# A change to a kernel

A Trainium2 kernel in raw Bass. Each change is traced through the code before it is run; then its result is given, and at the end why.

## The inputs

The reference program's inputs, by name, type and shape:

~~~text
L0_attn_x: float32 [4, 512, 128]
L0_attn_wq: float32 [1024, 128]
L0_attn_bq: float32 [1024]
L0_attn_wk: float32 [1024, 128]
L0_attn_bk: float32 [1024]
L0_attn_wv: float32 [1024, 128]
L0_attn_bv: float32 [1024]
L0_attn_wo: float32 [128, 1024]
L0_attn_bo: float32 [128]
L0_ffn_keys: float32 [16, 128]
L0_ffn_w1: float32 [16, 512, 128]
L0_ffn_b1: float32 [16, 512]
L0_ffn_w2: float32 [16, 128, 512]
L0_ffn_b2: float32 [16, 128]
L0_ffn_rw: float32 [16, 128]
L0_ffn_rb: float32 [16]
L0_c: float32 [4, 128]
L0_wmod: float32 [128, 768]
~~~

## The kernel

This version passes the check below. Parts that the changes do not touch are left out, as marked.

~~~python
import concourse.bass as bass
from concourse import mybir
from contextlib import ExitStack
B, S, E = 4, 512, 128
H, DH = 16, 64
HP = H * DH // 128
TOK = B * S
QT = S // 128
NX, F, TOPK = 16, 512, 4
FT = F // 128
UNITS = HP * B
STEPS = UNITS * QT
WS = 16.0
SCORE_SCALE = DH ** -0.5
INV = 256.0
EPS = 1e-5
NEG = -1.0e30
LAG = 3
ROUND = float(3 * 2 ** 22)
PHASES = [17, 16, 46]
FROM = [0, 17, 33]
BLOCKS = sum(PHASES)
FIRST_HALF = FROM[2] + 47 - PHASES[0]
PAGES = S * B // 128
REGION = (PAGES + 1) * 128
SPARE = NX + PHASES[2]
ROWS = B * S * TOPK
PT_BLOCKS = 3 * (QT - 1) + QT
RX, XT, YR, GR, W1R, W2R = 12, 4, 32, 4, 3, 4
ROW = 2 * E + 4 * NX
REC1, REC = F + FT, 2 * F + FT
FLAG = 2
def slot_a(u, i):
    b, hp = divmod(u, HP)
    if i == 0:
        return ("q", u + 2) if u + 2 < UNITS else None
    if i == 1:
        return ("n", u - 2) if u >= 2 else None
    if i == 2:
        return ("k", u + 2) if u + 2 < UNITS else None
    if hp == 1:
        return ("wo", b - 1, 1) if b else ("bvwo",)
    if hp == 5:
        return ("wo", b, 0)
    if b + 1 < B:
        return {0: None, 2: ("v", b + 1, 0), 3: ("v", b + 1, 1), 4: ("v", b + 1, 2),
                6: ("v", b + 1, 3), 7: ("v", b + 1, 4)}[hp]
    return None
def slot_b(u, i):
    b, hp = divmod(u, HP)
    if i == 2 and b + 1 < B and hp in (3, 4, 6):
        return ("v", b + 1, {3: 5, 4: 6, 6: 7}[hp])
    if i == 0 and hp == 1 and b + 1 < B:
        return ("ln1", b + 1)
    if i == 0 and b and hp in (4, 5):
        return ({4: "ln2", 5: "logit"}[hp], b - 1)
    if i == 1 and b and hp == 6:
        return ("count", b - 1)
    if i == 0 and b == 0 and hp == 4:
        return ("logc",)
    if i == 0 and b == B - 1 and hp == 1:
        return ("table", 0)
    return None
LN_ORDER = [(1, 0), (1, 1), (1, 2), (2, 0), (1, 3), (2, 1), (2, 2), (2, 3)]
LN_AT = {key: n + 1 for n, key in enumerate(LN_ORDER)}
TAIL = {2: ("n", UNITS - 1), 4: ("wo", B - 1, 1), 6: ("table", 1), 11: ("ln2", B - 1), 13: ("logit", B - 1),
        16: ("count", B - 1), 21: ("table", 2)}
SENDS = {B - 2: [n for n in range(2 * HP + 1)], B - 1: [0, 1, 2, 3, 4, 6, 7, 9, 10, 12, 13, 15, 16, 16, 16, 16, 18]}
SENDS_LATER = [2, 8, 10, 12, 16]
GIVEN_FIRST = 6
ADD_UP = [71, 73, 75, 77]
BY_POOL = 3
LAST_ORDER = [0, 5, 1, 2, 6, 3, 7, 4]
def middle_counts():
    order = [("q", 0), ("k", 0), ("q", 1), ("k", 1)]
    for u in range(UNITS):
        for i in range(QT):
            order += [job for job in (slot_a(u, i), slot_b(u, i)) if job]
    order.append(("n", UNITS - 2))
    order += [TAIL[n] for n in sorted(TAIL)]
    at, done, total = {}, {}, 0
    for n, job in enumerate(order):
        total += 2 if job[0] == "ln2" else 1
        at[job], done[job] = n + 1, total
    return order, at, done
def adaln_block(nc, x, c_t, wmod, w_qkv, b_qk, bv_t, wo_t, bo_rows, keys_t, rw_t, rb_row, w12, b2,
                cos_sin, future, identity, tri, numbers, blank, dummies, out):
    f32, f16, bf16, u32 = mybir.dt.float32, mybir.dt.float16, mybir.dt.bfloat16, mybir.dt.uint32
    ALU = mybir.AluOpType
    ACT = mybir.ActivationFunctionType
    AX = mybir.AxisListType
    ds = bass.ds
    JOBS, JOB_AT, JOB_DONE = middle_counts()
    with ExitStack() as ctx:
        def sb(name, shape, dt=f32):
            return ctx.enter_context(nc.sbuf_tensor(name, shape, dt))
        def sem(name):
            return ctx.enter_context(nc.semaphore(name))
        b2_flat = nc.dram_tensor("b2_flat", (2, NX, E), f16).ap()
        xg = nc.dram_tensor("xg", (NX * REGION + PHASES[2] * 128, ROW // 2), u32).ap()
        xg_pages = xg.rearrange("(n p) e -> n p e", p=128)
        yk = nc.dram_tensor("yk", (ROWS + SPARE * 128, E), f32).ap()
# ... lines 103 to 112 left out
        at = [NX * 2 * REC]
        def early(cols, dt=f32):
            words = cols if dt == f16 else 2 * cols
            at[0] -= words
            part = fw_flat[:, at[0]:at[0] + words]
            return part if dt == f16 else part.bitcast(dt)
        w_raw = early(3 * 1024)
        future_raw = early(128)
        bv_wide = early(HP * 128).rearrange("p (g e) -> p g e", g=HP)
        wm = early(6 * 128).rearrange("p (m e) -> p m e", m=6)
        silu_b = early(B * 128).rearrange("p (b e) -> p b e", b=B)
        b2_raw = early(E)[0:NX, :]
        b2_hl = early(2 * E, f16)[0:NX, :].rearrange("x (n e) -> x n e", n=2)
        EARLY_EXPERT = at[0] // (2 * REC)
        gate_a = sb("gate_a", [128, B, E])
        gate_b = sb("gate_b", [128, B, E])
        scale_b = sb("scale_b", [128, B, E])
        shift_b = sb("shift_b", [128, B, E])
        ident = sb("ident", [128, 128])
        ident_b = sb("ident_b", [128, 128], bf16)
        future_b = sb("future_b", [128, 128], bf16)
        rope = sb("rope", [128, 2, S])
        bqk = sb("bqk", [128, 2, HP])
        bv_col = sb("bv_col", [128, HP])
        bo_b = sb("bo_b", [128, E])
        c_col = sb("c_col", [128, B])
        c_tmp = sb("c_tmp", [128, B])
        silu_c = sb("silu_c", [128, B])
        mod_t = sb("mod_t", [128, 2, B])
        stats = sb("stats", [128, QT, 6])
        mv = sb("mv", [128, QT, 2])
        var_e = sb("var_e", [128, QT])
        rstd = sb("rstd", [128, QT])
# ... lines 146 to 156 left out
        p_sb = [[sb(f"p_sb{i}{a}", [128, (i + 1) * 128]) for a in range(2)] for i in range(QT)]
        pt_all = sb("pt_all", [128, 2, PT_BLOCKS, 128])
        pt_sb = [pt_all[:, a, :, :] for a in range(2)]
        row_max = [sb(f"row_max{v}", [128, 2 * QT]) for v in range(2)]
        row_sum = [sb(f"row_sum{v}", [128, 2 * QT]) for v in range(2)]
        row_inv = sb("row_inv", [128, 2 * QT])
        inv_parts = sb("inv_parts", [128, 2, 2 * QT], f16)
        ident_h = sb("ident_h", [128, 128], f16)
        waited = sb("waited", [128, 2])
        ot = sb("ot", [128, 4, S])
        stage = sb("stage", [128, REC1])
        k_t = sb("k_t", [128, NX])
        k_w = sb("k_w", [128, NX])
        rw_sb = sb("rw_sb", [128, NX])
        k_neg = sb("k_neg", [128, NX])
        ones = sb("ones", [128, 128])
        minus = sb("minus", [128, NX])
        rb_sb = sb("rb_sb", [1, NX])
        logit_c = sb("logit_c", [128, NX])
        tri_sb = sb("tri_sb", [128, 128], f16)
        ones_h = sb("ones_h", [128, 128], f16)
        num = sb("num", [128, 3 * NX + QT * TOPK + 2 * NX + 2])
        logit = sb("logit", [128, QT, NX])
# ... lines 180 to 206 left out
        def late(cols, dt=f32):
            words = cols if dt == f32 else cols // 2
            part = vo[0][:, :, :, :].rearrange("p g i d -> p (g i d)")[:, end[0]:end[0] + words]
            end[0] += words
            return part if dt == f32 else part.bitcast(dt)
# ... lines 212 to 226 left out
        bank = [ctx.enter_context(nc.psum_tensor(f"bank{n}", [128, 512], f32)) for n in range(2)]
        turned = ctx.enter_context(nc.psum_tensor("turned", [128, 2, 512], f32))
        bank += [turned[:, n, :] for n in range(2)]
        pair = [ctx.enter_context(nc.psum_tensor(f"pair{n}", [128, 2, 512], f32)) for n in range(2)]
        bank += [pair[n // 2][:, n % 2, :] for n in range(4)]
        ld_c, ld_wm, ld_k, ld_b, ld_bv = sem("ld_c"), sem("ld_wm"), sem("ld_k"), sem("ld_b"), sem("ld_bv")
        ld_wv, ld_wqk, ld_wo = sem("ld_wv"), sem("ld_wqk"), sem("ld_wo")
        ld_x = [sem(f"ld_x{b}") for b in range(B)]
        consts, cleared, bias_scaled, masks_here = (sem(n) for n in (
            "consts", "cleared", "bias_scaled", "masks_here"))
# ... lines 237 to 243 left out
        mid_ready, mid_free = sem("mid_ready"), sem("mid_free")
# ... lines 245 to 247 left out
        score_mm, maxed, exp_done, pt_mm, pt_a, pt_b, pv_mm, o_inv, o_ev, inverted, inv_high = (sem(n) for n in (
            "score_mm", "maxed", "exp_done", "pt_mm", "pt_a", "pt_b", "pv_mm", "o_inv", "o_ev", "inverted", "inv_high"))
# ... lines 250 to 252 left out
        keys_done, shifted, top_exp, w4_ready, taken_ready, slots_ready, owner_ready, found_ready = (sem(n) for n in (
            "keys_done", "shifted", "top_exp", "w4_ready", "taken_ready", "slots_ready", "owner_ready", "found_ready"))
# ... lines 255 to 265 left out
        def copies_by_dve(steps):
            return steps - (steps + QT - 1) // QT
        def h_hi(b):
            return hb[:, b, 0:S]
        def h_lo(b):
            return hb[:, b, S:2 * S]
        def rows_of(b):
            return hb[:, b, :].rearrange("p (t e) -> p t e", t=QT)
        def early_parts_used(engine):
            engine.wait_ge(split_lo, 3)
            engine.wait_ge(b2_out, 16)
            engine.wait_ge(wide_mm, 4)
            engine.wait_ge(mid_free, JOB_DONE[("bvwo",)])
            engine.wait_ge(masks_here, 3)
        block = ctx.enter_context(nc.Block())
        @block.sync
        def _(sp):
            def load_x(b):
                sp.dma_start(x_tok[:, b * QT:(b + 1) * QT, :],
                             x[b * S:(b + 1) * S, :].rearrange("(t p) e -> p t e", p=128)).then_inc(ld_x[b], 16)
            sp.dma_start(c_col[:, :], c_t).then_inc(ld_c, 16)
            load_x(0)
            sp.dma_start(ident[:, :], identity).then_inc(ld_wm, 16)
            sp.dma_start(wm, wmod.rearrange("p (m e) -> p m e", m=6)).then_inc(ld_wm, 16)
            sp.dma_start(w_raw[:, 0:2048], w_qkv[:, 0:2048]).then_inc(ld_wqk, 16)
            sp.dma_start(rope[:, :, :], cos_sin).then_inc(ld_b, 16)
            sp.dma_start(bqk[:, :, :], b_qk).then_inc(ld_b, 16)
            sp.dma_start(w_raw[:, 2048:3072], w_qkv[:, 2048:3072]).then_inc(ld_wv, 16)
            sp.dma_start(future_raw, future).then_inc(ld_b, 16)
            sp.dma_start(bv_col[:, :], bv_t).then_inc(ld_bv, 16)
            sp.dma_start(bo_b[:, :], bo_rows).then_inc(ld_bv, 16)
            sp.dma_start(wo_sb[:, :], wo_t).then_inc(ld_wo, 16)
            load_x(1)
            sp.dma_start(k_t[:, :], keys_t).then_inc(ld_k, 16)
            sp.dma_start(rw_sb[:, :], rw_t).then_inc(ld_k, 16)
            sp.dma_start(rb_sb[:, :], rb_row).then_inc(ld_k, 16)
            sp.dma_start(tri_sb[:, :], tri).then_inc(ld_k, 16)
            sp.dma_start(num[:, :], numbers).then_inc(ld_k, 16)
            sp.dma_start(b2_raw[:, :], b2).then_inc(ld_k, 16)
            sp.dma_start(stage[:, 0:F], w12[0, :, 0:F]).then_inc(fw_ld, 16)
            def clear(part):
                rows = slice(NX * REGION + part * 6 * 128, NX * REGION + min(part * 6 + 6, PHASES[2]) * 128)
                sp.dma_start(xg[rows, :], dummies[rows.start - NX * REGION:rows.stop - NX * REGION, :]).then_inc(cleared, 16)
            def swap(u, m):
                sp.wait_ge(mid_free, JOB_DONE[("qk"[m], u)])
                for p in range(2):
                    sp.dma_start(rot_s[m][p:128:2, :], raw[m][1 - p:128:2, :]).then_inc(swapped[m], 16)
# ... lines 313 to 350 left out
            def fill(e):
                row = sp.value_load(fill_at[0:1, e:e + 1], min_val=0, max_val=NX * REGION - 128)
                sp.dma_start(xg[ds(row, 128), :], blank).then_inc(filled, 16)
            def load_rows(half, n):
                if n == LAST_ORDER[0]:
                    for s in range(YR):
                        sp.wait_ge(given[s], 16 * len(range(s, (FIRST_HALF, BLOCKS)[half], YR)))
                if half:
                    sp.wait_ge(fin[0], n + 1)
                sp.dma_start(y_sel[n], yk[(half * 2 * QT + n) * 512:(half * 2 * QT + n + 1) * 512, :].rearrange("(p k) e -> p k e", k=TOPK)).then_inc(picked[n], 16)
            def store_tile(g, n):
                t = g * 2 * QT + n
                if g and n >= 2 * QT - BY_POOL:
                    sp.wait_ge(fin_pool, n - 2 * QT + BY_POOL + 1)
                else:
                    sp.wait_ge(fin[g], n + 1)
                sp.dma_start(out[t * 128:(t + 1) * 128, :], x_tok[:, t, :]).then_inc(stored, 16)
# ... lines 368 to 384 left out
        def _(pe):
            mm = nc.tensor.matmul
            def three(dst, a_hi, a_lo, b_hi, b_lo):
                mm(dst, a_hi, b_hi, start=True, stop=False)
                mm(dst, a_hi, b_lo, start=False, stop=False)
                return mm(dst, a_lo, b_hi, start=False, stop=True)
            def take_bank(job):
                n = JOB_AT[job] - 1
                if n:
                    pe.wait_ge(mid_free, JOB_DONE[JOBS[n - 1]])
                else:
                    pe.wait_ge(mod_ev, 1)
# ... lines 397 to 409 left out
            def project(u, m):
                job = ("qk"[m], u)
                b, hp = divmod(u, HP)
                take_bank(job)
                if job == ("q", 0):
                    pe.wait_ge(ln_lo, 1)
                if u == 0:
                    pe.wait_ge(split_lo, m + 1)
                cols = slice(hp * 128, hp * 128 + 128)
                three(bank[0][:, :], w_hi[:, m, cols], w_lo[:, m, cols], h_hi(b), h_lo(b)).then_inc(mid_ready, 1)
            def v_product(b, k, dst):
                t, part = divmod(k, 2)
                toks = slice(t * 128, (t + 1) * 128)
                cols = slice(part * 512, part * 512 + 512)
                return three(dst, h_hi(b)[:, toks], h_lo(b)[:, toks], w_hi[:, 2, cols], w_lo[:, 2, cols])
            def first_values(k):
                if k == 0:
                    pe.wait_ge(split_lo, 3)
                if 2 <= k < 6:
                    pe.wait_ge(wide_ev, k - 1)
                if k == 1:
                    pe.wait_ge(ln_f32, 1)
                if k == 7:
                    pe.wait_ge(v0_a, 1)
                v_product(0, k, bank[(7, 5, 1, 2, 3, 4, 6, 7)[k]][:, :]).then_inc(v0_mm, 1)
# ... lines 435 to 440 left out
            def job_on_pe(job):
                kind = job[0]
                if kind in ("q", "k"):
                    project(job[1], "qk".index(kind))
                    return
                take_bank(job)
                if kind == "n":
                    pe.wait_ge(o_inv, job[1] + 1)
                    for i in range(QT):
                        for part in range(2):
                            for a in range(2):
                                last = mm(bank[0][a * 64:a * 64 + 64, i * 128:(i + 1) * 128],
                                          inv_parts[:, part, 2 * i + a:2 * i + a + 1].broadcast_to([128, DH]),
                                          ident_h[:, :], start=part == 0, stop=part == 1, skip_group_check=True)
                elif kind == "ln1":
                    pe.wait_ge(ln_xn, job[1] + 1)
                    for t in range(QT):
                        last = nc.tensor.transpose(bank[0][:, t * 128:(t + 1) * 128], tok_f32[:, t, :], ident[:, :])
                elif kind == "v":
                    if job[2] == 0:
# ... lines 461 to 464 left out
                    pe.wait_ge(ld_wo, 16)
                    for hp in range(HP):
                        last = mm(bank[0][:, 0:E], bv_wide[:, hp, :], wo_sb[:, hp * E:(hp + 1) * E],
                                  start=hp == 0, stop=hp == HP - 1)
                elif kind == "logc":
                    pe.wait_ge(keys_done, 2)
                    mm(bank[0][:, 0:NX], ones[:, :], k_neg[:, :], start=True, stop=False)
                    last = mm(bank[0][:, 0:NX], ones[0:1, :], rb_sb[0:1, :], start=False, stop=True)
                elif kind == "wo":
                    b, part = job[1:]
                    heads = range(part * 4, part * 4 + 4)
                    pe.wait_ge(o_ev, b * HP + part * 4 + 4)
                    for i in range(QT):
                        toks = slice(i * 128, (i + 1) * 128)
# ... lines 479 to 485 left out
                elif kind == "logit":
                    pe.wait_ge(mid_free, JOB_DONE[("ln2", job[1])])
                    for t in range(QT):
                        toks = slice(t * 128, (t + 1) * 128)
# ... lines 490 to 508 left out
            def scores(u, i):
                g = u * QT + i
                if i == 0:
                    pe.wait_ge(rot_sum, u * 2 + 2)
                if g >= 2:
                    pe.wait_ge(exp_done, 2 * g - 2)
                elif g == 0:
                    pe.wait_ge(v0_a, 4)
                    pe.wait_ge(v0_v, 4)
                    pe.wait_ge(masks_here, 3)
                n = (i + 1) * 128
                for a in range(2):
                    rows = slice(a * 64, a * 64 + 64)
                    mm(pair[i % 2][:, a, 0:n], qk[rows, u % 2, 0, i * 128:(i + 1) * 128], qk[rows, u % 2, 1, 0:n],
                       start=True, stop=False, skip_group_check=True)
                for a in range(2):
                    last = mm(pair[i % 2][:, a, n - 128:n], ident_b[:, :], future_b[:, :], start=False, stop=True, skip_group_check=True)
                last.then_inc(score_mm, 1)
            def transposes(g):
                i = g % QT
                for a in range(2):
                    pe.wait_ge(exp_done, g * 2 + a + 1)
                    if g and (a == 0 or i == 1):
                        pe.wait_ge(pt_a, g)
                    elif g:
                        pe.wait_ge(pt_b, copies_by_dve(g))
                    for j in range(i + 1):
                        last = nc.tensor.transpose(bank[2 + a][:, j * 128:(j + 1) * 128],
                                                   p_sb[i][a][:, j * 128:(j + 1) * 128], ident[:, :])
                    last.then_inc(pt_mm, 1)
# ... lines 539 to 553 left out
            def turn(J):
                pe.wait_ge(ld_rows[J % RX], 16 * (J // RX + 1))
                if J >= 2:
                    pe.wait_ge((xt_a, xt_v)[J % 2], J // 2)
                else:
                    pe.wait_ge(exp_done, 2 * STEPS)
                for h in range(2):
                    last = mm(bank[6 + J % 2][:, h * E:(h + 1) * E], rows_in[J % RX][:, h * E:(h + 1) * E], ident_h[:, :],
                              start=True, stop=True, skip_group_check=True)
                last.then_inc(tr_mm, 1)
            def up(J):
                pe.wait_ge(expert_here, J + 1)
                pe.wait_ge((xt_a, xt_v)[J % 2], J // 2 + 1)
                if J >= 2:
                    pe.wait_ge(gelu_done, (J - 1) * FT)
                for f in range(FT):
                    cols = slice(f * 128, (f + 1) * 128)
                    last = three(bank[4 + J % 2][:, cols], w1_now[J % W1R][:, 0, cols], w1_now[J % W1R][:, 1, cols],
                                 xt[J % XT][:, 0, :], xt[J % XT][:, 1, :])
                last.then_inc(up_mm, 1)
            def down(J):
# ... lines 575 to 578 left out
                if J in FROM:
                    pe.wait_ge(mid_free, JOB_DONE[("table", FROM.index(J))])
                if J == 0:
                    pe.wait_ge(b2_here, 16)
# ... lines 583 to 589 left out
            for g in range(STEPS + QT):
                u, i = divmod(g, QT)
                if u < UNITS:
                    scores(u, i)
                    if slot_a(u, i):
                        job_on_pe(slot_a(u, i))
                elif i == 1:
                    job_on_pe(("n", UNITS - 2))
                if g == STEPS + 3:
                    up(0)
                    turn(2)
                if i == 3 and u:
                    values(u - 1)
                if 0 <= g - LAG < STEPS:
                    transposes(g - LAG)
                if u < UNITS and slot_b(u, i):
                    job_on_pe(slot_b(u, i))
                if g == STEPS + 2:
                    turn(0)
                    turn(1)
            for J in range(1, BLOCKS + FLAG):
                if J in TAIL:
                    job_on_pe(TAIL[J])
                if J < BLOCKS:
# ... lines 614 to 619 left out
        def _(act):
            A = nc.scalar.activation
            act.wait_ge(ld_c, 16)
            A(c_tmp[:, :], c_col[:, :], ACT.Exp, scale=-1.0).then_inc(silu_e, 1)
            def split_qkv(m):
                act.wait_ge((ld_wqk, ld_wqk, ld_wv)[m], 16)
                A(w_hi[:, m, :], w_raw[:, m * 1024:(m + 1) * 1024], ACT.Copy, scale=WS).then_inc(split_hi, 1)
            def ln_round(b):
                if b:
                    act.wait_ge(mid_free, JOB_DONE[("ln1", b)])
                else:
                    act.wait_ge(ln_f32, 1)
                A(h_hi(b), h_f32, ACT.Copy).then_inc(ln_hi, 1)
            def unscale(u, m):
                n = 2 * u + m
                if n >= 2:
                    act.wait_ge(rot_sum, n - 1)
                elif n == 0:
                    act.wait_ge(bias_scaled, 1)
                act.wait_ge(mid_ready, JOB_AT[("qk"[m], u)])
                A(raw[m][:, :], bank[0][:, :], ACT.Identity, bias=bqk[:, m, u % HP:u % HP + 1],
                  scale=(-SCORE_SCALE / WS, 1.0 / WS)[m]).then_inc(mid_free, 1)
            def v_out(b, k, src):
                t, part = divmod(k, 2)
                return vo[b % 2][:, part * 4:part * 4 + 4, t, :], src.rearrange("p (g d) -> p g d", g=4)
# ... lines 645 to 653 left out
            def first_values(k):
                act.wait_ge(v0_mm, k + 1)
                dst, src = v_out(0, k, bank[(7, 5, 1, 2, 3, 4, 6, 7)[k]][:, :])
                A(dst, src, ACT.Copy, scale=1.0 / WS).then_inc(v0_a, 1)
# ... lines 658 to 667 left out
            def exps(u, i):
                n = (i + 1) * 128
                act.wait_ge(maxed, u * QT + i + 1)
                if u:
                    act.wait_ge(pt_mm, 2 * ((u - 1) * QT + i + 1))
                for a in range(2):
                    k = 2 * i + a
                    A(p_sb[i][a][:, 0:n], pair[i % 2][:, a, 0:n], ACT.Exp, bias=row_max[u % 2][:, k:k + 1], scale=-1.0,
                      accum_out=row_sum[u % 2][:, k:k + 1]).then_inc(exp_done, 1)
            def evacuate(g):
                i = g % QT
                act.wait_ge(pt_mm, g * 2 + (2 if i == 0 else 1))
                if i == 0:
                    A(pt_all[:, :, 0, :], turned[:, :, 0:128], ACT.Copy).then_inc(pt_a, 1)
                    return
                A(pt_sb[0][:, i:4 * i + 1:3, :], bank[2][:, 0:(i + 1) * 128].rearrange("p (j k) -> p j k", k=128), ACT.Copy).then_inc(pt_a, 1)
            def job_on_act(job):
                kind = job[0]
                if kind in ("q", "k"):
                    unscale(job[1], "qk".index(kind))
                elif kind == "n":
                    act.wait_ge(mid_ready, JOB_AT[job])
                    A(ot[:, job[1] % 4, :], bank[0][:, :], ACT.Copy).then_inc(mid_free, 1)
                elif kind == "v" and job[2] < 5:
                    act.wait_ge(mid_ready, JOB_AT[job])
                    dst, src = v_out(job[1], job[2], bank[0][:, :])
                    A(dst, src, ACT.Copy, scale=1.0 / WS).then_inc(mid_free, 1)
                elif kind == "ln2":
                    act.wait_ge(mid_ready, JOB_AT[job])
                    act.wait_ge(ln_lo, min(B, job[1] + 3))
                    A(h_f32, bank[0][:, :], ACT.Copy).then_inc(mid_free, 1)
                    A(mid[:, :], bank[0][:, :], ACT.Square).then_inc(mid_free, 1)
            def row_round(b):
                act.wait_ge(tok_ready, b + 1)
                A(rows_of(b)[:, :, 0:E], tok_f32, ACT.Copy).then_inc(row_hi, 1)
            def top_exps(b):
                act.wait_ge(shifted, b + 1)
                A(w4[:, b, :, :], w4[:, b, :, :], ACT.Exp).then_inc(top_exp, 1)
            def expert_high(e):
                act.wait_ge(fw_ld, 16 * (e + 1))
                if e == EARLY_EXPERT:
                    early_parts_used(act)
                A(fw[:, e, 0:F], stage[:, 0:F], ACT.Copy, scale=WS).then_inc(fw_hi, 1)
            def gelu(J):
                if J == 0:
                    act.wait_ge(score_mm, STEPS)
                if J >= GR:
                    act.wait_ge(down_mm, J - GR + 1)
                act.wait_ge(up_mm, J + 1)
                for f in range(FT):
                    cols = slice(f * 128, (f + 1) * 128)
                    A(g_f32[J % GR][:, cols], bank[4 + J % 2][:, cols], ACT.Gelu, bias=b1_now[J % W1R][:, f:f + 1],
                      scale=1.0 / WS).then_inc(gelu_done, 1)
            def take_turned(J):
                act.wait_ge(tr_mm, J + 1)
                if J >= XT:
                    act.wait_ge(up_mm, J - XT + 1)
                elif J == 0:
                    act.wait_ge(o_ev, 3 * HP)
                A(xt[J % XT], bank[6][:, 0:2 * E].rearrange("p (h t) -> p h t", h=2), ACT.Copy, scale=INV).then_inc(xt_a, 1)
            def output_rows(J):
                act.wait_ge(down_mm, J + 1)
                act.wait_ge(pair_here, J + 1)
                if J >= YR:
                    act.wait_ge(given[J % YR], 16 * (J // YR))
                elif J == 0:
                    act.wait_ge(pv_mm, UNITS)
                A(y_sb[J % YR], bank[2 + J % 2][:, 0:E], ACT.Copy, scale=pair_of[:, J, 1:2]).then_inc(y_ev, 1)
            for g in range(STEPS + QT):
                u, i = divmod(g, QT)
# ... lines 738 to 741 left out
                if i % 2 and u < UNITS:
                    exps(u, i)
                if 0 <= g - LAG < STEPS:
                    evacuate(g - LAG)
                if i % 2 == 0 and u < UNITS:
                    exps(u, i)
                if g == STEPS + 2:
                    take_turned(0)
                if u >= UNITS:
                    continue
                if i == 3 and u % 2 == 0:
                    expert_high(u // 2)
                if b + 1 < B and hp == 1 and i == 1:
                    ln_round(b + 1)
                if b == 0 and hp == 6 and i == 0:
                    act.wait_ge(ld_k, 16 * 6)
                    A(b2_hl[:, 0, :], b2_raw[:, :], ACT.Copy, scale=WS).then_inc(b2_hi_done, 1)
                if b and hp == 3 and i == 2:
                    row_round(b - 1)
                if b and hp == 5 and i == 3:
                    top_exps(b - 1)
                if slot_b(u, i):
                    job_on_act(slot_b(u, i))
            for J in range(BLOCKS + FLAG):
                if J in TAIL:
                    job_on_act(TAIL[J])
                if J < BLOCKS:
                    gelu(J)
                if J + 2 < BLOCKS and J % 2 == 0:
                    take_turned(J + 2)
# ... lines 772 to 778 left out
        def _(dve):
            own = [0]
            def step(ins):
                own[0] += 1
                ins.then_inc(dve_own, 1)
                dve.wait_ge(dve_own, own[0])
            def settle(count):
                own[0] += count
                dve.wait_ge(dve_own, own[0])
            v = nc.vector
            v.memset(ones[:, :], 1.0).then_inc(consts, 1)
            v.memset(half[:, :], -0.5).then_inc(consts, 1)
            dve.wait_ge(ld_c, 16)
            dve.wait_ge(silu_e, 1)
            step(v.tensor_scalar_add(c_tmp[:, :], c_tmp[:, :], 1.0))
            step(v.reciprocal(c_tmp[:, :], c_tmp[:, :]))
            step(v.tensor_tensor(silu_c[:, :], c_col[:, :], c_tmp[:, :], ALU.mult))
            v.tensor_copy(silu_b, silu_c[:, :].unsqueeze(2).broadcast_to([128, B, 128])).then_inc(silu_v, 1)
            def statistics(b):
                for t in range(QT):
                    v.bn_stats(stats[:, t, :], x_tok[:, b * QT + t, :]).then_inc(dve_own, 1)
                settle(QT)
                for t in range(QT):
                    v.bn_aggr(mv[:, t, :], stats[:, t, :]).then_inc(dve_own, 1)
                settle(QT)
                v.tensor_scalar_add(var_e[:, :], mv[:, :, 1], EPS).then_inc(ln_var, 1)
            def normalise(ln, b):
                dve.wait_ge(ln_rstd, LN_AT[(ln, b)])
                for t in range(QT):
                    last = v.tensor_scalar(tok_f32[:, t, :], x_tok[:, b * QT + t, :], mv[:, t, 0:1], rstd[:, t:t + 1],
                                           ALU.subtract, ALU.mult)
                last.then_inc((ln_xn, tok_norm)[ln - 1], 1)
            def modulate(b, src):
                v.tensor_scalar(h_f32, src, mod_t[:, 1, b:b + 1], mod_t[:, 0, b:b + 1], ALU.mult, ALU.add).then_inc(ln_f32, 1)
            def qkv_low(m):
                dve.wait_ge(split_hi, m + 1)
                v.scalar_tensor_tensor(w_lo[:, m, :], w_raw[:, m * 1024:(m + 1) * 1024], WS, w_hi[:, m, :],
                                       ALU.mult, ALU.subtract).then_inc(split_lo, 1)
            dve.wait_ge(ld_x[0], 16)
            statistics(0)
# ... lines 819 to 835 left out
            def sine(u, m):
                dve.wait_ge(swapped[m], 32 * (u + 1))
                v.tensor_tensor(rot_s[m][:, :], rot_s[m][:, :], rope[:, 1, :], ALU.mult).then_inc(sin_done, 1)
            def v_out(b, k, src):
                t, part = divmod(k, 2)
                return vo[b % 2][:, part * 4:part * 4 + 4, t, :], src.rearrange("p (g d) -> p g d", g=4)
            def first_values(k):
                dve.wait_ge(v0_mm, k + 1)
                dst, src = v_out(0, k, bank[(7, 5, 1, 2, 3, 4, 6, 7)[k]][:, :])
                v.tensor_scalar(dst, src, 1.0 / WS, None, ALU.mult).then_inc(v0_v, 1)
# ... lines 846 to 856 left out
            def take_max(u, i):
                dve.wait_ge(score_mm, u * QT + i + 1)
                v.tensor_reduce(row_max[u % 2][:, 2 * i:2 * i + 2], pair[i % 2][:, :, 0:(i + 1) * 128],
                                axis=AX.X, op=ALU.min).then_inc(maxed, 1)
            def evacuate(g):
                i = g % QT
                if i == 0:
                    return
                dve.wait_ge(pt_mm, g * 2 + 2)
                v.tensor_copy(pt_sb[1][:, i:4 * i + 1:3, :], bank[3][:, 0:(i + 1) * 128].rearrange("p (j k) -> p j k", k=128)).then_inc(pt_b, 1)
            def invert(u):
                dve.wait_ge(exp_done, u * 8 + 8)
                if u:
                    dve.wait_ge(o_inv, u)
                v.reciprocal(row_inv[:, :], row_sum[u % 2][:, :]).then_inc(inverted, 1)
            def keep_size(n, part):
                gate, sign = (gate_a, gate_b)[n][:, :, :], mid[:, :].rearrange("p (b e) -> p b e", b=B)
                if part == 0:
                    step(v.tensor_scalar(sign, gate, 0.0, 2.0, ALU.is_ge, ALU.mult))
                elif part == 1:
                    step(v.scalar_tensor_tensor(gate, gate, -1.0, gate, ALU.mult, ALU.max))
                elif part == 2:
                    step(v.tensor_scalar_max(gate, gate, 0.25))
                else:
                    v.scalar_tensor_tensor(gate, sign, -1.0, gate, ALU.add, ALU.mult).then_inc(gates_kept, 1)
# ... lines 882 to 914 left out
            def take_logits(b):
                dve.wait_ge(mid_ready, JOB_AT[("logit", b)])
                v.tensor_tensor(logit[:, :, :], bank[0][:, 0:QT * NX].rearrange("p (t x) -> p t x", t=QT),
                                logit_c[:, :].unsqueeze(1).broadcast_to([128, QT, NX]), ALU.add).then_inc(mid_free, 1)
# ... lines 919 to 967 left out
            def ranks(b):
                dve.wait_ge(mid_ready, JOB_AT[("count", b)])
                if b:
                    step(v.tensor_copy(count[:, b, :], bank[0][:, QT * NX:(QT + 1) * NX]))
                if b == B - 1:
                    v.tensor_tensor(fill_at[0:1, :], count[0:1, b, :], num[0:1, NX:2 * NX], ALU.add).then_inc(fill_ready, 1)
                v.tensor_tensor(rank[:, :, :], bank[0][:, 0:QT * NX].rearrange("p (t x) -> p t x", t=QT),
                                num[:, NX:2 * NX].unsqueeze(1).broadcast_to([128, QT, NX]), ALU.add).then_inc(mid_free, 1)
                dve.wait_ge(mid_free, JOB_DONE[("count", b)])
            def slots_of(b, part):
                each = [128, QT, TOPK, NX]
                if part == 0:
                    step(v.tensor_tensor(onehot[:, :, :, :], onehot[:, :, :, :],
                                         rank[:, :, :].unsqueeze(2).broadcast_to(each), ALU.mult))
                else:
                    step(v.tensor_reduce(slot_f[:, :, :], onehot[:, :, :, :], axis=AX.X, op=ALU.add))
                    v.tensor_copy(slot[:, b, :, :], slot_f[:, :, :]).then_inc(slots_ready, 1)
            def whole(dst, counts, shift):
                step(v.tensor_scalar(dst, counts, 1.0 / 128, shift / 128, ALU.mult, ALU.add))
                step(v.tensor_scalar_add(dst, dst, ROUND))
                step(v.tensor_scalar_add(dst, dst, -ROUND))
# ... lines 989 to 1028 left out
            def take_table(phase):
                n, j = PHASES[phase], FROM[phase]
                at_16 = num[0:2 * NX, 5 * NX + QT * TOPK + 1:5 * NX + QT * TOPK + 2]
                dve.wait_ge(mid_ready, JOB_AT[("table", phase)])
                v.tensor_copy(owner[0:1, 0, j:j + n], bank[0][0:1, 0:n]).then_inc(owner_ready, 1)
                v.tensor_copy(owner[0:1, 1, j:j + n], bank[0][0:1, 64:64 + n]).then_inc(owner_ready, 1)
                v.tensor_scalar(hot[:, j:j + n], bank[0][0:2 * NX, 0:n], at_16, 1.0 / WS, ALU.is_equal, ALU.mult).then_inc(mid_free, 1)
            def prepare(hp, i):
                if hp == 0 and i == 3:
                    dve.wait_ge(ld_bv, 32)
                    v.tensor_copy(bv_wide, bv_col[:, :].unsqueeze(2).broadcast_to([128, HP, 128])).then_inc(bv_here, 1)
                if hp == 1 and i == 0:
                    dve.wait_ge(ld_k, 16 * 6)
                    v.scalar_tensor_tensor(k_w[:, :], k_t[:, :], 2.0, rw_sb[:, :], ALU.mult, ALU.add).then_inc(keys_done, 1)
                    v.scalar_tensor_tensor(k_neg[:, :], k_t[:, :], -1.0, k_t[:, :], ALU.mult, ALU.mult).then_inc(keys_done, 1)
                if hp == 2 and i == 0:
                    dve.wait_ge(wide_ev, 4)
                if hp in (2, 3) and i % 2 == 0:
                    keep_size(0, (hp - 2) * 2 + i // 2)
                if hp == 4:
                    keep_size(1, i)
                if hp == 7 and i == 0:
                    dve.wait_ge(b2_hi_done, 1)
                    v.scalar_tensor_tensor(b2_hl[:, 1, :], b2_raw[:, :], WS, b2_hl[:, 0, :], ALU.mult, ALU.subtract).then_inc(b2_split, 1)
            def follow(b, hp, i):
                at = (hp, i)
# ... lines 1055 to 1097 left out
            def take_turned(J):
                dve.wait_ge(tr_mm, J + 1)
                if J >= XT:
                    dve.wait_ge(up_mm, J - XT + 1)
                elif J == 1:
                    dve.wait_ge(o_ev, 3 * HP)
                v.tensor_scalar(xt[J % XT], bank[7][:, 0:2 * E].rearrange("p (h t) -> p h t", h=2), INV, None, ALU.mult).then_inc(xt_v, 1)
# ... lines 1105 to 1146 left out
            def add_up(half, n):
                t = half * 2 * QT + n
                dve.wait_ge(gates_kept, 2)
                dve.wait_ge(picked[n], 16 * (half + 1))
                total = mid[:, n % 4 * E:(n % 4 + 1) * E]
                step(v.tensor_reduce(total, y_sel[n].rearrange("p k e -> p e k"), axis=AX.X, op=ALU.add))
                step(v.tensor_tensor(total, total, gate_b[:, t // QT, :], ALU.mult))
                v.tensor_tensor(x_tok[:, t, :], x_tok[:, t, :], total, ALU.add).then_inc(fin[half], 1)
# ... lines 1155 to 1202 left out
        def _(pool):
            g = nc.gpsimd
            own = [0]
            def step(ins):
                own[0] += 1
                ins.then_inc(pool_own, 1)
                pool.wait_ge(pool_own, own[0])
            def rsqrt(ln, b):
                pool.wait_ge(consts, 2)
                pool.wait_ge(ln_var, LN_AT[(ln, b)])
                g.tensor_tensor(rstd[:, :], var_e[:, :], half[:, :], ALU.pow).then_inc(ln_rstd, 1)
            def rotated(u, m):
                n = 2 * u + m
                pool.wait_ge(swapped[m], 32 * (u + 1))
                g.tensor_tensor(raw[m][:, :], raw[m][:, :], rope[:, 0, :], ALU.mult).then_inc(cos_done, 1)
                if u >= 2:
                    pool.wait_ge(score_mm, (u - 1) * QT)
                pool.wait_ge(cos_done, n + 1)
                pool.wait_ge(sin_done, n + 1)
                g.tensor_tensor(qk[:, u % 2, m, :], raw[m][:, :], rot_s[m][:, :], ALU.add).then_inc(rot_sum, 1)
            def inverse_parts(u):
                pool.wait_ge(inverted, u + 1)
                if u:
                    pool.wait_ge(mid_ready, JOB_AT[("n", u - 1)])
                g.tensor_scalar(inv_parts[:, 0, :], row_inv[:, :], INV, None, ALU.mult).then_inc(inv_high, 1)
                pool.wait_ge(inv_high, 2 * u + 1)
                g.tensor_scalar(row_inv[:, :], row_inv[:, :], INV, None, ALU.mult).then_inc(inv_high, 1)
                pool.wait_ge(inv_high, 2 * u + 2)
                g.tensor_tensor(inv_parts[:, 1, :], row_inv[:, :], inv_parts[:, 0, :], ALU.subtract).then_inc(o_inv, 1)
            def tokens_low(b):
                pool.wait_ge(ln_hi, b + 1)
                g.tensor_tensor(h_lo(b), h_f32, h_hi(b), ALU.subtract).then_inc(ln_lo, 1)
            every = [128, QT, E]
            def add_attention(b):
                pool.wait_ge(gates_kept, 1)
                pool.wait_ge(mid_free, JOB_DONE[("wo", b, 1)])
                part = mid[:, :].rearrange("p (t e) -> p t e", t=QT)
                tiles = x_tok[:, b * QT:(b + 1) * QT, :]
                g.tensor_tensor(part, part, gate_a[:, b, :].unsqueeze(1).broadcast_to(every), ALU.mult).then_inc(gated, 1)
                pool.wait_ge(gated, b + 1)
                g.tensor_tensor(tiles, tiles, part, ALU.add).then_inc(added, 1)
            def scale_tokens(b):
                pool.wait_ge(wide_ev, 4)
                pool.wait_ge(tok_norm, b + 1)
                g.tensor_tensor(tok_f32, tok_f32, scale_b[:, b, :].unsqueeze(1).broadcast_to(every), ALU.mult).then_inc(tok_scaled, 1)
                pool.wait_ge(tok_scaled, b + 1)
                g.tensor_tensor(tok_f32, tok_f32, shift_b[:, b, :].unsqueeze(1).broadcast_to(every), ALU.add).then_inc(tok_ready, 1)
            def rows_low(b):
                pool.wait_ge(row_hi, b + 1)
                g.tensor_tensor(rows_of(b)[:, :, E:2 * E], tok_f32, rows_of(b)[:, :, 0:E], ALU.subtract).then_inc(row_lo, 1)
            def send(b, tile, k):
                if k == 0 and tile == 0:
                    pool.wait_ge(slots_ready, b + 1)
                    pool.wait_ge(row_lo, b + 1)
                    pool.wait_ge(w4_ready, b + 1)
                g.indirect_dma_start(out=xg, out_offset=bass.IndirectOffsetOnAxis(ap=slot[:, b, tile, k:k + 1], axis=0),
                                     in_=hb_words[:, b, tile * (ROW // 2):(tile + 1) * (ROW // 2)], in_offset=None).then_inc(scattered[b], 16)
            def sends(b, some):
                for n in some:
                    send(b, n // TOPK, n % TOPK)
            def give(J):
                pool.wait_ge(row_here, J // 2 + 1)
                pool.wait_ge(y_ev, J + 1)
                g.indirect_dma_start(out=yk, out_offset=bass.IndirectOffsetOnAxis(ap=row_of[:, J:J + 1], axis=0),
                                     in_=y_sb[J % YR], in_offset=None).then_inc(given[J % YR], 16)
            def add_up(n):
                t = 2 * QT + n
                total, two = tmp[:, 0, 0:E], tmp[:, 1, 0:2 * E].rearrange("p (k e) -> p k e", k=2)
                pool.wait_ge(picked[n], 32)
                step(g.tensor_tensor(two, y_sel[n][:, 0:2, :], y_sel[n][:, 2:4, :], ALU.add))
                step(g.tensor_tensor(total, two[:, 0, :], two[:, 1, :], ALU.add))
                step(g.tensor_tensor(total, total, gate_b[:, t // QT, :], ALU.mult))
                g.tensor_tensor(x_tok[:, t, :], x_tok[:, t, :], total, ALU.add).then_inc(fin_pool, 1)
# ... lines 1276 to 1318 left out
_OUTS = [((TOK, E), 'float32')]
def kernel(**inputs):
# ... lines 1321 to 1323 left out
    def arr(name):
        return np.asarray(inputs[name])
    wq, wk, wv = arr("L0_attn_wq"), arr("L0_attn_wk"), arr("L0_attn_wv")
    bq, bk = arr("L0_attn_bq"), arr("L0_attn_bk")
    laid = {
# ... lines 1329 to 1338 left out
        "rb_row": arr("L0_ffn_rb").reshape(1, NX),
        "w12": np.concatenate([
            arr("L0_ffn_w1").transpose(0, 2, 1),
            arr("L0_ffn_b1").reshape(NX, FT, 128).transpose(0, 2, 1),
            arr("L0_ffn_w2").transpose(0, 2, 1).reshape(NX, FT, 128, E).transpose(0, 2, 1, 3).reshape(NX, 128, FT * E)], axis=2),
        "b2": arr("L0_ffn_b2"),
        "tri": np.triu(np.ones((128, 128), np.float16), 1),
        "numbers": np.concatenate([
            np.broadcast_to(np.concatenate([np.arange(NX), np.arange(NX) * REGION, np.arange(NX) * (PAGES + 1)]), (128, 3 * NX)),
            np.arange(S * TOPK).reshape(QT, 128, TOPK).transpose(1, 0, 2).reshape(128, -1),
            np.broadcast_to(np.concatenate([np.ones(NX - 1), [1 - NX], np.ones(NX - 1), [0]]), (128, 2 * NX)),
            np.arange(128)[:, None], np.arange(128)[:, None] % NX], axis=1).astype(np.float32),
        "blank": np.concatenate([np.zeros((128, E)), np.stack([ROWS + np.arange(NX)[None, :] * 128 + np.arange(128)[:, None],
# ... lines 1352 to 1359 left out
    table = np.stack([np.cos(angle), np.sin(angle) * sign], axis=1)
# ... lines 1361 to 1366 left out
    for name, a in laid.items():
        a = np.ascontiguousarray(a)
        arrays[f"in_{name}"] = a
        aps[name] = nc.dram_tensor(f"in_{name}", a.shape, mybir.dt.from_np(a.dtype), kind="ExternalInput").ap()
    out = nc.dram_tensor("out_0", (TOK, E), mybir.dt.float32, kind="ExternalOutput").ap()
# ... lines 1372 to 1375 left out
~~~

## The check

Each version is built for the chip and then run in the instruction-level simulator with its race detector on. The run must end, and the outputs must be finite and agree with the reference within bounds. A version can fail by a data race, a semaphore race, a deadlock, NaN or inf, wrong values, a read of memory that it has not written, or a refusal by the build. The simulator fills memory that was never written with NaN and refuses most reads of bytes that still belong to an earlier tile.

## Change 1, to the kernel above

~~~diff
--- before.py
+++ after.py
@@ -61,9 +61,11 @@
     if i == 0 and b == B - 1 and hp == 1:
         return ("table", 0)
     return None
+def slot_c(u, i):
+    return ("t", u - 2) if i == 0 and u >= 2 else None
 LN_ORDER = [(1, 0), (1, 1), (1, 2), (2, 0), (1, 3), (2, 1), (2, 2), (2, 3)]
 LN_AT = {key: n + 1 for n, key in enumerate(LN_ORDER)}
-TAIL = {2: ("n", UNITS - 1), 4: ("wo", B - 1, 1), 6: ("table", 1), 11: ("ln2", B - 1), 13: ("logit", B - 1),
+TAIL = {1: ("t", UNITS - 1), 2: ("n", UNITS - 1), 4: ("wo", B - 1, 1), 6: ("table", 1), 11: ("ln2", B - 1), 13: ("logit", B - 1),
         16: ("count", B - 1), 21: ("table", 2)}
 SENDS = {B - 2: [n for n in range(2 * HP + 1)], B - 1: [0, 1, 2, 3, 4, 6, 7, 9, 10, 12, 13, 15, 16, 16, 16, 16, 18]}
 SENDS_LATER = [2, 8, 10, 12, 16]
@@ -75,8 +77,8 @@
     order = [("q", 0), ("k", 0), ("q", 1), ("k", 1)]
     for u in range(UNITS):
         for i in range(QT):
-            order += [job for job in (slot_a(u, i), slot_b(u, i)) if job]
-    order.append(("n", UNITS - 2))
+            order += [job for job in (slot_a(u, i), slot_b(u, i), slot_c(u, i)) if job]
+    order += [("t", UNITS - 2), ("n", UNITS - 2)]
     order += [TAIL[n] for n in sorted(TAIL)]
     at, done, total = {}, {}, 0
     for n, job in enumerate(order):
@@ -84,7 +86,7 @@
         at[job], done[job] = n + 1, total
     return order, at, done
 def adaln_block(nc, x, c_t, wmod, w_qkv, b_qk, bv_t, wo_t, bo_rows, keys_t, rw_t, rb_row, w12, b2,
-                cos_sin, future, identity, tri, numbers, blank, dummies, out):
+                cos_sin, future, identity, tri, pick, numbers, blank, dummies, out):
     f32, f16, bf16, u32 = mybir.dt.float32, mybir.dt.float16, mybir.dt.bfloat16, mybir.dt.uint32
     ALU = mybir.AluOpType
     ACT = mybir.ActivationFunctionType
@@ -123,6 +125,7 @@
         silu_b = early(B * 128).rearrange("p (b e) -> p b e", b=B)
         b2_raw = early(E)[0:NX, :]
         b2_hl = early(2 * E, f16)[0:NX, :].rearrange("x (n e) -> x n e", n=2)
+        bv_col, c_col, c_tmp = early(HP), early(B), early(B)
         EARLY_EXPERT = at[0] // (2 * REC)
         gate_a = sb("gate_a", [128, B, E])
         gate_b = sb("gate_b", [128, B, E])
@@ -133,10 +136,7 @@
         future_b = sb("future_b", [128, 128], bf16)
         rope = sb("rope", [128, 2, S])
         bqk = sb("bqk", [128, 2, HP])
-        bv_col = sb("bv_col", [128, HP])
         bo_b = sb("bo_b", [128, E])
-        c_col = sb("c_col", [128, B])
-        c_tmp = sb("c_tmp", [128, B])
         silu_c = sb("silu_c", [128, B])
         mod_t = sb("mod_t", [128, 2, B])
         stats = sb("stats", [128, QT, 6])
@@ -160,9 +160,10 @@
         row_max = [sb(f"row_max{v}", [128, 2 * QT]) for v in range(2)]
         row_sum = [sb(f"row_sum{v}", [128, 2 * QT]) for v in range(2)]
         row_inv = sb("row_inv", [128, 2 * QT])
-        inv_parts = sb("inv_parts", [128, 2, 2 * QT], f16)
+        inv_parts = sb("inv_parts", [128, QT, 32], f16)
+        inv_turned = sb("inv_turned", [128, 128], f16)
+        pick_sb = sb("pick_sb", [128, 128], f16)
         ident_h = sb("ident_h", [128, 128], f16)
-        waited = sb("waited", [128, 2])
         ot = sb("ot", [128, 4, S])
         stage = sb("stage", [128, REC1])
         k_t = sb("k_t", [128, NX])
@@ -300,6 +301,7 @@
             sp.dma_start(rw_sb[:, :], rw_t).then_inc(ld_k, 16)
             sp.dma_start(rb_sb[:, :], rb_row).then_inc(ld_k, 16)
             sp.dma_start(tri_sb[:, :], tri).then_inc(ld_k, 16)
+            sp.dma_start(pick_sb[:, :], pick).then_inc(ld_k, 16)
             sp.dma_start(num[:, :], numbers).then_inc(ld_k, 16)
             sp.dma_start(b2_raw[:, :], b2).then_inc(ld_k, 16)
             sp.dma_start(stage[:, 0:F], w12[0, :, 0:F]).then_inc(fw_ld, 16)
@@ -445,13 +447,16 @@
                     return
                 take_bank(job)
                 if kind == "n":
+                    if job[1] == 0:
+                        pe.wait_ge(ld_k, 16 * 7)
+                    for i in range(QT):
+                        rows = slice(i * 32, i * 32 + 4)
+                        last = mm(bank[0][:, i * 128:(i + 1) * 128], pick_sb[rows, :], inv_turned[rows, :],
+                                  start=True, stop=True, skip_group_check=True, tile_position=(i * 32, 0))
+                elif kind == "t":
                     pe.wait_ge(o_inv, job[1] + 1)
-                    for i in range(QT):
-                        for part in range(2):
-                            for a in range(2):
-                                last = mm(bank[0][a * 64:a * 64 + 64, i * 128:(i + 1) * 128],
-                                          inv_parts[:, part, 2 * i + a:2 * i + a + 1].broadcast_to([128, DH]),
-                                          ident_h[:, :], start=part == 0, stop=part == 1, skip_group_check=True)
+                    last = mm(bank[0][:, 0:128], inv_parts[:, :, :].rearrange("p i c -> p (i c)"), ident_h[:, :],
+                              start=True, stop=True, skip_group_check=True)
                 elif kind == "ln1":
                     pe.wait_ge(ln_xn, job[1] + 1)
                     for t in range(QT):
@@ -593,6 +598,8 @@
                     scores(u, i)
                     if slot_a(u, i):
                         job_on_pe(slot_a(u, i))
+                elif i == 0:
+                    job_on_pe(("t", UNITS - 2))
                 elif i == 1:
                     job_on_pe(("n", UNITS - 2))
                 if g == STEPS + 3:
@@ -604,6 +611,8 @@
                     transposes(g - LAG)
                 if u < UNITS and slot_b(u, i):
                     job_on_pe(slot_b(u, i))
+                if u < UNITS and slot_c(u, i):
+                    job_on_pe(slot_c(u, i))
                 if g == STEPS + 2:
                     turn(0)
                     turn(1)
@@ -688,6 +697,9 @@
                 elif kind == "n":
                     act.wait_ge(mid_ready, JOB_AT[job])
                     A(ot[:, job[1] % 4, :], bank[0][:, :], ACT.Copy).then_inc(mid_free, 1)
+                elif kind == "t":
+                    act.wait_ge(mid_ready, JOB_AT[job])
+                    A(inv_turned[:, :], bank[0][:, 0:128], ACT.Copy, scale=INV).then_inc(mid_free, 1)
                 elif kind == "v" and job[2] < 5:
                     act.wait_ge(mid_ready, JOB_AT[job])
                     dst, src = v_out(job[1], job[2], bank[0][:, :])
@@ -745,6 +757,8 @@
                     evacuate(g - LAG)
                 if i % 2 == 0 and u < UNITS:
                     exps(u, i)
+                if i == 0 and u >= 2:
+                    job_on_act(("t", u - 2))
                 if g == STEPS + 2:
                     take_turned(0)
                 if u >= UNITS:
@@ -754,7 +768,7 @@
                 if b + 1 < B and hp == 1 and i == 1:
                     ln_round(b + 1)
                 if b == 0 and hp == 6 and i == 0:
-                    act.wait_ge(ld_k, 16 * 6)
+                    act.wait_ge(ld_k, 16 * 7)
                     A(b2_hl[:, 0, :], b2_raw[:, :], ACT.Copy, scale=WS).then_inc(b2_hi_done, 1)
                 if b and hp == 3 and i == 2:
                     row_round(b - 1)
@@ -788,6 +802,7 @@
             v = nc.vector
             v.memset(ones[:, :], 1.0).then_inc(consts, 1)
             v.memset(half[:, :], -0.5).then_inc(consts, 1)
+            v.memset(inv_parts[:, :, :], 0.0).then_inc(consts, 1)
             dve.wait_ge(ld_c, 16)
             dve.wait_ge(silu_e, 1)
             step(v.tensor_scalar_add(c_tmp[:, :], c_tmp[:, :], 1.0))
@@ -1038,7 +1053,7 @@
                     dve.wait_ge(ld_bv, 32)
                     v.tensor_copy(bv_wide, bv_col[:, :].unsqueeze(2).broadcast_to([128, HP, 128])).then_inc(bv_here, 1)
                 if hp == 1 and i == 0:
-                    dve.wait_ge(ld_k, 16 * 6)
+                    dve.wait_ge(ld_k, 16 * 7)
                     v.scalar_tensor_tensor(k_w[:, :], k_t[:, :], 2.0, rw_sb[:, :], ALU.mult, ALU.add).then_inc(keys_done, 1)
                     v.scalar_tensor_tensor(k_neg[:, :], k_t[:, :], -1.0, k_t[:, :], ALU.mult, ALU.mult).then_inc(keys_done, 1)
                 if hp == 2 and i == 0:
@@ -1223,12 +1238,15 @@
             def inverse_parts(u):
                 pool.wait_ge(inverted, u + 1)
                 if u:
-                    pool.wait_ge(mid_ready, JOB_AT[("n", u - 1)])
-                g.tensor_scalar(inv_parts[:, 0, :], row_inv[:, :], INV, None, ALU.mult).then_inc(inv_high, 1)
+                    pool.wait_ge(mid_ready, JOB_AT[("t", u - 1)])
+                else:
+                    pool.wait_ge(consts, 3)
+                inverse = row_inv[:, :].rearrange("p (i a) -> p i a", a=2)
+                g.tensor_scalar(inv_parts[:, :, 0:2], inverse, INV, None, ALU.mult).then_inc(inv_high, 1)
                 pool.wait_ge(inv_high, 2 * u + 1)
                 g.tensor_scalar(row_inv[:, :], row_inv[:, :], INV, None, ALU.mult).then_inc(inv_high, 1)
                 pool.wait_ge(inv_high, 2 * u + 2)
-                g.tensor_tensor(inv_parts[:, 1, :], row_inv[:, :], inv_parts[:, 0, :], ALU.subtract).then_inc(o_inv, 1)
+                g.tensor_tensor(inv_parts[:, :, 2:4], inverse, inv_parts[:, :, 0:2], ALU.subtract).then_inc(o_inv, 1)
             def tokens_low(b):
                 pool.wait_ge(ln_hi, b + 1)
                 g.tensor_tensor(h_lo(b), h_f32, h_hi(b), ALU.subtract).then_inc(ln_lo, 1)
@@ -1342,6 +1360,7 @@
             arr("L0_ffn_b1").reshape(NX, FT, 128).transpose(0, 2, 1),
             arr("L0_ffn_w2").transpose(0, 2, 1).reshape(NX, FT, 128, E).transpose(0, 2, 1, 3).reshape(NX, 128, FT * E)], axis=2),
         "b2": arr("L0_ffn_b2"),
+        "pick": (((np.arange(128)[:, None] % 32 < 4) & (np.arange(128)[:, None] % 2 == np.arange(128)[None, :] // DH)) / INV).astype(np.float16),
         "tri": np.triu(np.ones((128, 128), np.float16), 1),
         "numbers": np.concatenate([
             np.broadcast_to(np.concatenate([np.arange(NX), np.arange(NX) * REGION, np.arange(NX) * (PAGES + 1)]), (128, 3 * NX)),
~~~

### Trace

**Step 1, hunks in order.**
- `slot_c(u, i)` returns `("t", u-2)` at i = 0 for u ≥ 2. `TAIL` gains 1: ("t", 31).
- `middle_counts` appends slot_c after slot_b, then ("t", 30), ("n", 30).
- `adaln_block` gains the parameter `pick`.
- `bv_col, c_col, c_tmp` move into the `early` region of `fw_flat`. `EARLY_EXPERT` is computed after them.
- `inv_parts` becomes [128, 4, 32] f16. `inv_turned` and `pick_sb` are new. `waited` goes.
- SP gains a pick load on `ld_k`.
- PE: "n" becomes four K = 4 matmuls, and "t" one K = 128 matmul, both into bank[0]. The loop calls them at slot_c and at g = STEPS.
- ACT: "t" evacuates bank[0] to `inv_turned`. Its call stands after `exps` at i = 0.
- The `ld_k` counts become 16*7.
- DVE gets a memset of `inv_parts` on `consts`.
- Pool writes `inv_parts` in the new layout.
- The host gains `pick`.

**Step 2, early region.** The total is 16*2056 = 32896 words. Old use is 6144+256+2048+1536+1024+256+256 = 11520, so at[0] = 21376. The new parts take 16+8+8 = 32, giving 21344. Divided by 2056 both give 10, so `EARLY_EXPERT` stays 10, and the offset is even, so the f32 bitcast is aligned. Can expert 10 overwrite a part still in use? `early_parts_used` waits for `wide_mm` 4, behind the silu chain that reads c_col and c_tmp, and for `JOB_DONE[("bvwo",)]`, behind `bv_wide`, the reader of bv_col. The printed ACT writer of expert 10 is covered by these waits.

**Step 3, load counts.** `ld_k` receives keys, rw, rb, tri, pick, num and b2: seven loads, 112. The printed waits are 16*7. Full increments of all seven are needed, so partial DMA completions cannot satisfy the wait. PE waits for 112 before the first read of `pick_sb`, in ("n", 0).

**Step 4, inv_parts.** The memset covers all 128 columns, and `inverse_parts(0)` waits `consts` 3. Only DVE's three printed memsets raise `consts`, unless a left-out line does. Later trips wait `mid_ready` ≥ `JOB_AT[("t", u-1)]`, an increment attached to the "t" matmul, so the old operand has been read. High parts go to columns i*32+a, low parts to i*32+2+a. The low write follows both `inv_high` waits.

**Step 5, scale.** Does multiplying by INV twice spoil the values? Parts hold 256*inv. `turn` multiplies by `ident_h` and its evacuation scales by INV, which indicates `ident_h` = I/256; its writer is not printed. The "t" product is then inv, and the ACT scale gives 256*inv. `pick` holds 1/256, so the "n" product is inv, as before. For i = 1 the rows are 32..35; even rows carry head 0 high and low, odd rows head 1, and `pick` maps p%2 to column//64. The arithmetic agrees.

**Step 6, operands.** "t" has f16 stationary [128,128] and f16 moving [128,128]. "n" has stationary [4,128] and moving [4,128], both starting at partition 32i, with tile position (32i, 0) matching. The output is bank[0][:, 128i:128i+128], 512 f32 in all, one bank. Yet these are four different row tiles writing all quadrants of one bank, back to back with nothing between them. The Trainium skill's PSUM page says such writes from different row tiles raise PSUM_COLLISION at four or more fp32 columns; here there are 128. `scores` puts its two row halves into separate banks. This is a chip hazard from ("n", 0) at u = 3 on. Whether the simulator reports it is not shown by the code.

**Step 7, job order on PE and ACT.** At (u, 0) the list order is slot_a, slot_b, slot_c. PE issues scores, slot_a, transposes, slot_b, slot_c, the same order. ACT runs:

`if i == 0 and u >= 2: job_on_act(("t", u - 2))`

and only later, at the end of the body:

`if slot_b(u, i): job_on_act(slot_b(u, i))`.

ACT thus takes "t" before the slot_b job, opposite to the list. Does a slot_b job at i = 0 have ACT as its evacuator?

**Step 8, trips by hand.**
- u = 2: slot_b(2,0) is None, since hp = 2. "t" 0 follows ("q", 4). Nothing crosses.
- u = 4: slot_b is ("logc",). `job_on_act` has no printed branch for it, so ACT can go on waiting while another engine frees the bank.
- u = 9: slot_b is ("ln1", 2), likewise without an ACT branch. `ln_round` waits for its evacuation, at i = 1.
- u = 12: divmod(12, 8) = (1, 4), so slot_a(12,0) = ("q", 14), slot_b(12,0) = ("ln2", 0), slot_c(12,0) = ("t", 10).

Let JOB_AT[("ln2", 0)] = m and JOB_DONE = D. Then JOB_AT[("t", 10)] = m+1, and D includes ln2's two increments.

**Step 9, u = 12 followed.** PE computes ln2 into bank[0], and `mid_ready` reaches m. It then comes to ("t", 10): `take_bank` does `pe.wait_ge(mid_free, JOB_DONE[JOBS[n - 1]])`, here D. The value is D-2. Both missing increments are ACT's: the copy to `h_f32` and the Square to `mid`, under `elif kind == "ln2"` in `job_on_act`. ACT at g = 48 finishes `exps(12, 0)` and enters ("t", 10): `act.wait_ge(mid_ready, JOB_AT[job])`, which needs m+1. Only PE's "t" can supply that.

PE waits for ACT's ln2, and ACT waits for PE's "t" before it reaches ln2. Could left-out ACT lines 738–741 run ln2 early? They stand where b, hp and slot_a are handled, and the printed tail call already issues slot_b; a second ln2 would break the counts. Could DVE add the two? `total += 2` for ln2 equals the two ACT increments exactly. The cycle closes.

**Step 10, remaining places.** The same crossing recurs at u = 20 and 28 (ln2 1 and 2). At u = 13 the slot_b job is logit, evacuated by DVE through `take_logits`, and would not cross. The tail puts "t" 31 at J = 1 before "n" 31 at J = 2, in the same order on both engines. `inv_turned` overwrite: "t" u+1 takes the bank only after "n" u has been evacuated, so its readers are finished.

**Step 11, weighing.** The row tiles sharing bank[0] are a possible bank conflict, met earlier, but dependent on what the simulator models. The PE/ACT cycle at u = 12 is certain on every schedule, as both queues are in order. The forecast is that the run stops with PE held on `mid_free` and ACT on `mid_ready`.

Verdict before the run: it deadlocks (chance of passing: 3 in 100).

### Result

The version failed with a data race.

~~~text
PsumBankConflict: PSUM bank conflict (core 0): PE WRITE(bank0) and the earlier PE WRITE(bank0) both use PSUM bank 0, partitions 0-31, and nothing orders them: the earlier instruction is PE instruction #161 and engine PE is only synchronized with PE instructions through #156. PSUM collision: two Tensor Engine matmuls from different row tiles (stationary operands at SBUF partitions 0 and 32, tiling mode 32x128) write the same PSUM bank quadrant (partitions 0-127 and 0-127) without ordering. The PE array runs different row tiles of one tiling mode concurrently; on trn2 this is NRT error 1004 (PSUM_COLLISION) at 4 or more fp32 columns per matmul and silently wrong sums at 1-2 columns.
Prior Instruction I-2172 :  PE Matmult wait:S[ld_k]>=112 out=[dt.float32@bank0_set:[[512, 128], [1, 128]]] in=[dt.float16@inv_turned_set:[[128, 4], [1, 128]], dt.float16@pick_sb_set:[[128, 4], [1, 128]]] start_tensor_calc=True stop_tensor_calc=True tile_size=(32, 128) tile_position=(0, 0) 
Current Instruction I-2173 :  PE Matmult out=[dt.float32@bank0_set+128:[[512, 128], [1, 128]]] in=[dt.float16@inv_turned_set+4096:[[128, 4], [1, 128]], dt.float16@pick_sb_set+4096:[[128, 4], [1, 128]]] start_tensor_calc=True stop_tensor_calc=True tile_size=(32, 128) tile_position=(32, 0) 
~~~

## Trying a fix

Step 6 found it: I-2172 and I-2173 are ("n", 0)'s tiles at positions (0, 0) and (32, 0), both writing bank0. Each must wait for its predecessor; inv_high's semaphore is freed for that by step. Step 9's hidden crossing is cured by putting slot_c before slot_b, as ACT does.

~~~diff
--- before.py
+++ after.py
@@ -78,5 +78,5 @@
     for u in range(UNITS):
         for i in range(QT):
-            order += [job for job in (slot_a(u, i), slot_b(u, i), slot_c(u, i)) if job]
+            order += [job for job in (slot_a(u, i), slot_c(u, i), slot_b(u, i)) if job]
     order += [("t", UNITS - 2), ("n", UNITS - 2)]
     order += [TAIL[n] for n in sorted(TAIL)]
@@ -247,6 +247,6 @@
         sin_done, cos_done, rot_sum, qk_hi_done, qk_lo_done = (sem(n) for n in (
             "sin_done", "cos_done", "rot_sum", "qk_hi_done", "qk_lo_done"))
-        score_mm, maxed, exp_done, pt_mm, pt_a, pt_b, pv_mm, o_inv, o_ev, inverted, inv_high = (sem(n) for n in (
-            "score_mm", "maxed", "exp_done", "pt_mm", "pt_a", "pt_b", "pv_mm", "o_inv", "o_ev", "inverted", "inv_high"))
+        score_mm, maxed, exp_done, pt_mm, pt_a, pt_b, pv_mm, o_inv, o_ev, inverted, row_tile_mm = (sem(n) for n in (
+            "score_mm", "maxed", "exp_done", "pt_mm", "pt_a", "pt_b", "pv_mm", "o_inv", "o_ev", "inverted", "row_tile_mm"))
         fw_ld, fw_hi, fw_lo, fw2_ld = sem("fw_ld"), sem("fw_hi"), sem("fw_lo"), sem("fw2_ld")
         half_sum, gated, added = sem("half_sum"), sem("gated"), sem("added")
@@ -452,6 +452,10 @@
                     for i in range(QT):
                         rows = slice(i * 32, i * 32 + 4)
+                        if i:
+                            pe.wait_ge(row_tile_mm, job[1] * (QT - 1) + i)
                         last = mm(bank[0][:, i * 128:(i + 1) * 128], pick_sb[rows, :], inv_turned[rows, :],
                                   start=True, stop=True, skip_group_check=True, tile_position=(i * 32, 0))
+                        if i < QT - 1:
+                            last.then_inc(row_tile_mm, 1)
                 elif kind == "t":
                     pe.wait_ge(o_inv, job[1] + 1)
@@ -610,8 +614,8 @@
                 if 0 <= g - LAG < STEPS:
                     transposes(g - LAG)
+                if u < UNITS and slot_c(u, i):
+                    job_on_pe(slot_c(u, i))
                 if u < UNITS and slot_b(u, i):
                     job_on_pe(slot_b(u, i))
-                if u < UNITS and slot_c(u, i):
-                    job_on_pe(slot_c(u, i))
                 if g == STEPS + 2:
                     turn(0)
@@ -1243,8 +1247,6 @@
                     pool.wait_ge(consts, 3)
                 inverse = row_inv[:, :].rearrange("p (i a) -> p i a", a=2)
-                g.tensor_scalar(inv_parts[:, :, 0:2], inverse, INV, None, ALU.mult).then_inc(inv_high, 1)
-                pool.wait_ge(inv_high, 2 * u + 1)
-                g.tensor_scalar(row_inv[:, :], row_inv[:, :], INV, None, ALU.mult).then_inc(inv_high, 1)
-                pool.wait_ge(inv_high, 2 * u + 2)
+                step(g.tensor_scalar(inv_parts[:, :, 0:2], inverse, INV, None, ALU.mult))
+                step(g.tensor_scalar(row_inv[:, :], row_inv[:, :], INV, None, ALU.mult))
                 g.tensor_tensor(inv_parts[:, :, 2:4], inverse, inv_parts[:, :, 0:2], ALU.subtract).then_inc(o_inv, 1)
             def tokens_low(b):
~~~

The three increments per "n" job order its four tiles, and take_bank orders the first one and the next job. At u = 12 PE and ACT both take ("t", 10) before ("ln2", 0). Pool's step keeps the two waits of inverse_parts, so the semaphore total stays the same. The risks are a left-out user of inv_high, and left-out DVE or Pool lines that give o_inv only after a slot_b job or scores(u, 1). A pass is likely. Chance of passing: 77 in 100.

The patched version passed the check.

The run confirms that the patched version passes the whole check; it was not run on a chip. The waits on `row_tile_mm` put each row tile after its predecessor's completion, so the bank conflict is cured. The four tiles give up their overlap, while the transposed form of the change stays. Neither the job reorder nor the move of Pool to `step` was run alone, and no run showed the deadlock itself.

## Why change 1 failed

The deciding rule is in the message and on the Trainium skill's PSUM page: different row tiles must not write one bank quadrant at the same time. Queue order does not prevent it, and disjoint columns do not help. A chip would be harmed, since 128 fp32 columns are enough for error 1004.

In the kernel before the change, each "n" matmul contracted all 128 partitions, so there were no separate row tiles.

The trace in hindsight. Step 11 went wrong. Step 6 had the exact hazard, the rule and the 128 columns, but left open whether the simulator reports it, and step 11 set it below the later cycle as "dependent on what the simulator models". The check runs with the race detector on and names a data race first among the failures. `slot_a` also puts ("n", 0) well before u = 12, with four matmuls and no wait between them on every schedule.

Step 6 also misplaces the job: `return ("n", u - 2) if u >= 2 else None` gives ("n", 0) at u = 2, not u = 3. Step 1 misplaces the "n" calls: only "t" is called at `slot_c` and at g = STEPS, while "n" stays at `slot_a`, at g = STEPS + 1 and in `TAIL`.

The cycle of steps 7 to 9 was not reached by the failing run, but it holds on the printed lines. ACT takes ("t", 10) before ("ln2", 0), whereas PE needs both `mid_free` increments of ln2 before it issues "t". The patched version does not have it: the job list and PE now take the `slot_c` job before the `slot_b` job, in the order that ACT already had.

To carry over. When matmuls are moved to operand slices starting at different 32-partition rows, check that no two row tiles of one tiling mode write one PSUM bank quadrant without a wait or an explicit drain between them, disjoint columns included. A hazard met at an earlier trip, of a kind that the check looks for, outranks a later deadlock.
